# A change to a kernel

A Trainium2 kernel in raw Bass. Each change is traced through the code before it is run; then its result is given, and at the end why.

## The inputs

From the reference program:

~~~python
kernel_name = 'mk_metaformer_d1_conv_nchw768_r4_6ead0f'
~~~

The reference program's inputs, by name, type and shape:

~~~text
x: float32 [8, 192, 16, 16]
L0_conv_Wq: float32 [192, 192]
L0_conv_Wk: float32 [192, 192]
L0_conv_Wv: float32 [192, 192]
L0_conv_Wo_w: float32 [192, 192]
L0_conv_Wo_b: float32 [192]
L0_conv_rel_pos_bias: float32 [12, 225]
L0_conv_rel_coords: int32 [64, 64]
L0_ffn_Ws: float32 [192, 9]
L0_ffn_bs: float32 [9]
L0_ffn_W1: float32 [9, 192, 768]
L0_ffn_b1: float32 [9, 768]
L0_ffn_W2: float32 [9, 768, 192]
L0_ffn_b2: float32 [9, 192]
~~~

## The kernel

This version passes the check below. Parts that the changes do not touch are left out, as marked.

~~~python
from contextlib import ExitStack
import concourse.bass as bass
from concourse import mybir
F32 = mybir.dt.float32
F16 = mybir.dt.float16
I32 = mybir.dt.int32
U32 = mybir.dt.uint32
ALU = mybir.AluOpType
ACT = mybir.ActivationFunctionType
AX = mybir.AxisListType.X
B, C, IMG = 8, 192, 16
WS, NH = 8, 12
HD = C // NH
L = WS * WS
T = 128
# ... lines 16 to 21 left out
TBL = (2 * WS - 1) ** 2
TH = (TBL + 1) // 2
HG = 4
RG = HG * HD
GW = HG * L
HEAD_GROUPS = (0, 2, 1)
NP = NH // 2
PAIRS = [g * HG // 2 + n for g in HEAD_GROUPS for n in range(HG // 2)]
# ... lines 30 to 32 left out
S_SCALE = 1.0 / float(HD) ** 0.5
# ... lines 34 to 48 left out
def packed_transposes(pe, bank, rows, ident16):
    for block in range(4):
        mm = pe.transpose(bank[:, block, :], rows[:, block * 128:(block + 1) * 128], ident16[:, :])
# ... lines 52 to 58 left out
def build(nc, x, Wq, Wk, Wv, Wo_w, Wo_b, rpb, rel, Ws, bs, W1, b1, W2, b2, out):
# ... lines 60 to 62 left out
    b1_rows = nc.dram_tensor("b1_rows", (2, NE, FF), F16, kind="Internal").ap()
    bias_by_head = nc.dram_tensor("bias_by_head", (NH, L, L), F32, kind="Internal").ap()
# ... lines 65 to 128 left out
def attention(nc, g):
# ... lines 130 to 135 left out
    x, Wo_b, rpb, rel, Ws, bs, W1, b1, W2, b2 = (
        g[n] for n in ("x", "Wo_b", "rpb", "rel", "Ws", "bs", "W1", "b1", "W2", "b2"))
    mats = [g["Wq"], g["Wk"], g["Wv"], g["Wo_w"]]
    bias_by_head, b1_rows = g["bias_by_head"], g["b1_rows"]
    VB = 4
    XI = 2
    HOT_E, WATT_E = NE - 6, NE - 2
    SB = 3
    HP = 32
    LG = L // 4
    PR = 2 * HD
    with ExitStack() as ctx:
# ... lines 148 to 160 left out
        sc = sb("sc", [128, SB, NH * L], F32)
# ... lines 162 to 165 left out
        bias = sb("bias", [128, NH * L], F32)
# ... lines 167 to 169 left out
        mask8 = sb("mask8", [128, 2 * HG], F32)
        mask = sb("mask", [128, HG], F32)
        parity = sb("parity", [128, 2], F32)
        tab16 = sb("tab16", [TH, 2, 2, HP], F16)
        minus_row = sb("minus_row", [128, 1], F32)
# ... lines 175 to 179 left out
        mx = sb("mx", [128, 2, NH], F32)
        rden = sb("rden", [128, NH], F32)
# ... lines 182 to 193 left out
        HL = L // 2
        idx = [xhl[:, :, :].rearrange("p t c -> p (t c)")[:, 0:2 * HL * L].bitcast(I32),
            x2_room[:, :, :, :].rearrange("p t b c -> p (t b c)")[:, NT * C - HL * L:NT * C].bitcast(I32)]
        room = xhT[:, :, :, :].rearrange("p t b n -> p (t b n)").bitcast(F32)
        tab = room[0:NH, 0:2 * TH]
# ... lines 199 to 206 left out
        hot = w2flat[0:TH, HOT_E * per_e:HOT_E * per_e + 2 * L * L].rearrange("p (k l m) -> p k l m", k=2, l=L)
        away = sc[:, :, :].rearrange("p s c -> p (s c)").bitcast(F16)[:, 0:2 * HL * L].rearrange(
            "p (i c) -> p i c", i=2)
        bias_rows = pT[:, :, :, :].rearrange("p s n q -> p (s n q)")[:, 0:2 * 8 * L].rearrange(
# ... lines 211 to 221 left out
        idx_loaded = [sem("idx_loaded0"), sem("idx_loaded1")]
        tab_mm = sem("tab_mm")
        small_loaded = sem("small_loaded")
        tab_loaded = sem("tab_loaded")
# ... lines 226 to 233 left out
        consts = sem("consts")
        dve_consts = sem("dve_consts")
        tails_ready = sem("tails_ready")
        wt_mm = sem("wt_mm")
        wt_kept = sem("wt_kept")
        small_hi = sem("small_hi")
# ... lines 240 to 242 left out
        hot_ready = sem("hot_ready")
        bias_mm = sem("bias_mm")
        bias_kept = sem("bias_kept")
        bias_stored = sem("bias_stored")
        away_ready = sem("away_ready")
# ... lines 248 to 298 left out
        PE_PROGRAM = (("weights_to_keys_0", 4), ("x_to_tokens", 0), ("attended_to_channels", 5),
                      ("weights_to_keys_1", 4), ("project_values", 1), ("xh_to_channels", 7),
                      ("output_projection", 5), ("project", 1), ("attend", 4), ("even_scores", 2),
                      ("normed_to_channels", 0), ("logits", 7), ("odd_scores", 2))
        ACT_PROGRAM = (("keep_x", 0), ("keep_attendedT", 5), ("scale_w2", 1), ("keep_values_0", 1), ("cast_w1", 1),
                       ("weightsT_0", 4), ("keep_xhT", 7), ("cast_w2", 1), ("xh_high", XH_LAG), ("keep_queries", 1),
                       ("exponentials", 3), ("keep_normedT", 0), ("scale_w1", 0))
        DVE_PROGRAM = (("add_bias", 3), ("statistics_1", 0), ("row_max", 3), ("keep_values_1", 1), ("weightsT_1", 4),
                       ("xh", XH_LAG), ("normed", 0), ("residual", 5), ("normalise", 4), ("keep_logits", 7),
                       ("head_blocks", 1))
        POOL_PROGRAM = (("softmax_shift", 3), ("split_w1", 2), ("xh_low", 6), ("split_w2", 1))
        STEPS = NT + 1 + max(lag for program in (PE_PROGRAM, ACT_PROGRAM, DVE_PROGRAM, POOL_PROGRAM)
                             for _, lag in program)
        HALVES = 2 * (NE - 1)
        FIRST_SPLIT = 1
        STEPS = max(STEPS, FIRST_SPLIT + HALVES + max(lag for _, lag in POOL_PROGRAM))
        WEIGHT_STAGES = ("scale_w1", "cast_w1", "scale_w2", "cast_w2", "split_w1", "split_w2")
        BIAS_BANKS = (p_s[:, 0:512], p_s[:, 512:1024])
        def values(h):
            return p_v[h * L:(h + 1) * L, 0:C].rearrange("p (w n d) -> p w n d", w=2, n=NP)
        def score_cols(place):
            return slice(place * GW, (place + 1) * GW)
        def stages(step, program, functions):
            by_name = {f.__name__: f for f in functions}
            for name, lag in program:
                if name in WEIGHT_STAGES:
                    half = step - FIRST_SPLIT - lag
                    if 0 <= half < HALVES:
                        by_name[name](half // 2, half % 2)
                elif 0 <= step - lag < NT:
                    by_name[name](step - lag)
        def ahead(stage, t, other):
            names = [name for name, _ in PE_PROGRAM]
# ... lines 332 to 337 stand in the diff
                for half in range(2):
                    sp.dma_start(stage[half * LC:(half + 1) * LC, MIX, :], weights[128:C]).then_inc(loaded, 16)
            def image(b):
                if b >= XI:
                    sp.wait_ge(xT_mm, TPI * (b - XI + 1))
                sp.dma_start(xin[:, b % XI, :, :],
# ... lines 344 to 366 stand in the diff
                sp.dma_start(wsr[place:place + 1, BIAS, :], bs.unsqueeze(0)).then_inc(small_loaded, 16)
            sp.dma_start(b1stage, b1).then_inc(small_loaded, 16)
            for half in range(2):
                sp.dma_start(b2stage[half * ER:half * ER + NE, :], b2).then_inc(small_loaded, 16)
            image(1)
            sp.wait_ge(consts0, 9)
            sp.dma_start(w1s[LC:128, :, BIAS, :], zeros[LC:128, :].unsqueeze(1).to_broadcast([128 - LC, NE, FF])
                         ).then_inc(w1_zeroed, 16)
            def load_main(e):
                if e >= 2:
                    sp.wait_ge(w1_lo, e - 1)
                if e == NE - 1:
                    sp.wait_ge(tail_lo, e)
                sp.dma_start(main_stage(e), W1[e][0:128]).then_inc(main_loaded[e % 2], 16)
            def load_tail(e):
                if e >= 2:
                    sp.wait_ge(tail_lo, e - 1)
                for half in range(2):
                    sp.dma_start(tail_stage(e)[half * LC:(half + 1) * LC, :], W1[e][128:C]
                                 ).then_inc(tail_loaded[e % 2], 16)
            def load_w2(e):
                if e >= 2:
                    sp.wait_ge(w2_lo, 2 * (e - 1))
                if e + 1 >= HOT_E:
                    sp.wait_ge(bias_mm, 1)
                    sp.wait_ge(wt_mm, 4)
                sp.dma_start(w2_stage(e), W2[e].rearrange("(f p) c -> p f c", p=128)).then_inc(w2_loaded[e % 2], 16)
            def copy_tail(e):
                sp.wait_ge(tail_hi, e + 1)
                sp.dma_start(w1s[0:LC, e, BIAS, :], w1s[0:LC, e, MIX, :]
                             ).then_inc(tails_copied if e else first_tail_copied, 16)
            for e in range(2):
# ... lines 399 to 406 stand in the diff
            sp.wait_ge(b1_parked, 16)
            for half in range(2):
                sp.dma_start(w1s[LC + half:LC + half + 1, :, BIAS, :], b1_rows[half:half + 1, :, :]
                             ).then_inc(b1_stored, 16)
            for e in range(2, NE):
                if e + 1 < B:
                    image(e + 1)
                if e < NE - 1:
                    load_main(e)
                    load_w2(e)
                    load_tail(e)
                else:
                    load_w2(e)
                    load_tail(e)
                    load_main(e)
                copy_tail(e - 2)
            copy_tail(NE - 2)
            for i, (a, b) in enumerate(((0, NT - 4), (NT - 4, NT))):
                sp.wait_ge(xh_lo, b)
                sp.wait_ge(tails_ready, 2)
# ... lines 427 to 437 left out
        def gpsimd_part(pool):
# ... lines 439 to 455 left out
            pool.affine_select(out=mask8[:, :], in_=mask8[:, :], compare_op=ALU.is_ge, fill=0.0, base=0,
                               pattern=[[-HD, 2 * HG]], channel_multiplier=1).then_inc(consts0, 1)
            pool.wait_ge(consts0, 14)
            pool.affine_select(out=mask8[:, :], in_=mask8[:, :], compare_op=ALU.is_ge, fill=0.0, base=HD - 1,
                               pattern=[[HD, 2 * HG]], channel_multiplier=-1).then_inc(consts0, 1)
            pool.wait_ge(consts0, 15)
            pool.tensor_tensor(mask[:, :], mask8[:, 0:HG], mask8[:, HG:2 * HG], ALU.add).then_inc(consts0, 1)
            pool.wait_ge(consts0, 16)
            pool.tensor_tensor(parity[:, :], mask[:, 0:2], mask[:, 2:HG], ALU.add).then_inc(consts0, 1)
            pool.iota(minus_row[:, :], [[0, 1]], base=0, channel_multiplier=-1,
# ... lines 466 to 482 left out
            pool.memset(ones16[:, :], 1.0).then_inc(consts, 1)
            def softmax_shift(t):
                pool.wait_ge(s_max, t + 1)
                s = sc[:, t % SB, :].rearrange("p (h m) -> p h m", h=NH)
                pool.tensor_tensor(s, s, mx[:, t % 2, :].unsqueeze(2).to_broadcast([128, NH, L]),
# ... lines 488 to 522 left out
            for step in range(STEPS):
                if step == 4:
                    pool.dma_start(ys[0:NT * T, :].rearrange("(t p) c -> p t c", p=T),
                                   zeros[:, 0:2 * C].bitcast(F32).unsqueeze(1).to_broadcast([128, NT, C])
                                   ).then_inc(ys_zeroed, 16)
                if step < NT + XH_LAG:
                    deviations(step)
                stages(step, POOL_PROGRAM, (softmax_shift, xh_low, split_w1, split_w2))
        def scalar_part(act, tile):
            for i in range(2):
                act.dma_start(idx[i], rel.rearrange("l m -> (l m)")[i * HL * L:(i + 1) * HL * L].unsqueeze(0)
                              .to_broadcast([128, HL * L])).then_inc(idx_loaded[i], 16)
            def keep_weights():
                for m, bank in enumerate((p_qk, p_v, p_t[0], p_t[1])):
                    act.wait_ge(wt_mm, m + 1)
                    by_half = bank[0:CH, 0:2 * C].rearrange("p (k o) -> p k o", k=2)
                    if m == 1:
                        act.activation(wT[:, :, C:C + RG], by_half[:, :, 128:C], ACT.Copy)
                        act.activation(wT[:, :, C + RG:2 * C], by_half[:, :, 0:128], ACT.Copy).then_inc(wt_kept, 1)
                    else:
                        act.activation(wT[:, :, m * C:(m + 1) * C] if m < 3 else woT[0:CH, :, :], by_half, ACT.Copy
                                       ).then_inc(wt_kept, 1)
            def keep_table():
                act.wait_ge(tab_mm, 1)
                act.activation(tab16[:, :, 0, 0:NH], p_s[0:TH, 0:2 * NH].rearrange("p (k h) -> p k h", k=2), ACT.Copy
                               ).then_inc(small_hi, 1)
            def small_weights():
                act.wait_ge(small_loaded, 16 * 10)
# ... lines 551 to 566 stand in the diff
            def keep_normedT(t):
                act.wait_ge(xnT_mm, t + 1)
                if t >= 2:
                    act.wait_ge(qk_mm, t - 1)
                    act.wait_ge(v_mm, t - 1)
                act.activation(xnT[:, t % 2, :, :], p_n[0:CH, 0:2 * T].rearrange("p (k n) -> p k n", k=2),
                               ACT.Copy).then_inc(xnT_ready, 1)
            def keep_queries(t):
                act.wait_ge(qk_mm, t + 1)
                if t >= 2:
# ... lines 577 to 584 stand in the diff
                    act.wait_ge(pv_mm, t - VB + 1)
                if t == 0:
                    act.wait_ge(dve_consts, 11)
                act.activation(v2[0:L, t % VB, :, :, 0, 0:HD], values(0), ACT.Copy).then_inc(v_kept[0], 1)
            def exponentials(t):
                act.wait_ge(s_sub, t + 1)
                act.activation(sc[:, t % SB, :], sc[:, t % SB, :], ACT.Exp).then_inc(p_ready, 1)
            def weightsT_0(t):
                act.wait_ge(pT_mm[0], t + 1)
                if t >= 2:
                    act.wait_ge(pv_mm, t - 1)
                act.activation(pT[:, t % 2, 0:3, :], p_t[0][:, 0:3 * T].rearrange("p (n q) -> p n q", n=3), ACT.Copy
                               ).then_inc(pT_kept[0], 1)
            def keep_attendedT(t):
                act.wait_ge(oT_mm, t + 1)
                if t >= 1:
                    act.wait_ge(wo_mm, t)
                act.activation(oT[0:CH, :, :], p_n[0:CH, 0:2 * T].rearrange("p (k n) -> p k n", k=2),
                               ACT.Copy).then_inc(oT_ready, 1)
            def xh_high(t):
                act.wait_ge(xh_ready, t + 1)
                act.activation(xhl[:, t, C:HW], xhf[:, 128:C], ACT.Copy)
                act.activation(xhl[:, t, 0:C], xhf[:, :], ACT.Copy).then_inc(xh_hi, 1)
            def keep_xhT(t):
# ... lines 609 to 614 left out
                act.activation(xhT[:, t, :, :], p_n[:, 0:2 * T].bitcast(F16).rearrange("p (b n) -> p b n", b=4),
                               ACT.Copy).then_inc(xhT_ready, 1)
            def scale_w1(e, tail):
                if tail:
                    act.wait_ge(tail_loaded[e % 2], 16 * 2 * (e // 2 + 1))
                    act.activation(tail_stage(e), tail_stage(e), ACT.Copy, scale=SF).then_inc(w1_scaled, 1)
                else:
                    act.wait_ge(main_loaded[e % 2], 16 * (e // 2 + 1))
                    if e >= 1:
                        act.wait_ge(w1_lo, e)
                    act.activation(main_stage(e), main_stage(e), ACT.Copy, scale=SF).then_inc(w1_scaled, 1)
            def cast_w1(e, tail):
                act.wait_ge(w1_scaled, 2 * e + tail + 1)
                if tail:
                    act.activation(w1s[:, e, MIX, :], tail_stage(e), ACT.Copy).then_inc(tail_hi, 1)
                else:
                    act.activation(w1s[:, e, HI, :], main_stage(e), ACT.Copy).then_inc(w1_hi, 1)
            def scale_w2(e, half):
                if half == 0:
                    act.wait_ge(w2_loaded[e % 2], 16 * (e // 2 + 1))
                    if e >= 1:
                        act.wait_ge(w2_lo, 2 * e - 1)
                r = slice(half * NF // 2, (half + 1) * NF // 2)
                act.activation(w2_stage(e)[:, r, :], w2_stage(e)[:, r, :], ACT.Copy, scale=SF).then_inc(w2_scaled, 1)
            def cast_w2(e, half):
# ... lines 640 to 650 stand in the diff
                                           keep_attendedT, xh_high, keep_xhT, scale_w1, cast_w1, scale_w2, cast_w2))
                if 0 <= step - DRAIN_STEP < DRAIN:
                    tile(step - DRAIN_STEP)
        def vector_part(dve, tile):
            dve.memset(tab[:, :], 0.0).then_inc(dve_consts, 1)
            dve.memset(wsr[LC:128, BIAS, :], 0.0).then_inc(dve_consts, 1)
            dve.memset(b2stage[:, :], 0.0).then_inc(dve_consts, 1)
            dve.memset(v2[:, 0:2, :, :, :, :], 0.0).then_inc(dve_consts, 1)
            dve.memset(tab16[:, :, :, :], 0.0).then_inc(dve_consts, 1)
            def more_constants():
                dve.memset(v2[:, 2:VB, :, :, :, :], 0.0).then_inc(dve_consts, 1)
                dve.memset(oT[CH:CH + 1, 0, :], 1.0).then_inc(dve_consts, 1)
                dve.wait_ge(dve_consts, 7)
                for h in range(2):
                    for w in range(2):
                        dve.memset(v2[64 * h:64 * h + 64, :, w, :, h, HD], 1.0).then_inc(dve_consts, 1)
            def tails():
                dve.wait_ge(away_ready, 2)
                dve.memset(xhl[:, :, ONE:XW], 0.0).then_inc(tails_ready, 1)
                dve.wait_ge(tails_ready, 1)
                dve.memset(xhl[:, :, ONE:ONE + 2], 1.0).then_inc(tails_ready, 1)
            def table_low():
                dve.wait_ge(small_hi, 1)
                dve.tensor_tensor(tab16[:, :, 1, 0:NH], p_s[0:TH, 0:2 * NH].rearrange("p (k h) -> p k h", k=2),
                                  tab16[:, :, 0, 0:NH], ALU.subtract).then_inc(small_lo, 1)
            def small_weights():
                dve.wait_ge(small_hi, 4)
                dve.wait_ge(consts, 1)
                for lo, src, hi in (
                        (ws16[:, LO, :], wsr[:, HI, :], ws16[:, HI, :]),
                        (ws16[LC:128, MIX, :], wsr[LC:128, MIX, :], ws16[LC:128, MIX, :]),
                        (ws16[LC:LC + 1, BIAS, :], wsr[LC:LC + 1, BIAS, :], ws16[LC:LC + 1, BIAS, :]),
                        (b2s[ER:2 * ER, :], b2stage[ER:2 * ER, :], b2s[ER:2 * ER, :]),
                        (b1hl[:, 1, :], b1stage, b1hl[:, 0, :])):
                    dve.scalar_tensor_tensor(out=lo, in0=src, scalar=SF, in1=hi, op0=ALU.mult,
                                             op1=ALU.subtract).then_inc(small_lo, 1)
                dve.tensor_scalar(pid[ER:2 * ER, :], pid[ER:2 * ER, :], float(-ER), None, ALU.add
                                  ).then_inc(pid_ready, 1)
# ... lines 689 to 700 stand in the diff
                    dve.wait_ge(xnT_mm, t)
                dve.tensor_scalar(blocks(xn[:, :]), x2[:, t], mv[:, t % 2, 0, 0:1], rstd[:, t % 2, 0:1],
                                  ALU.subtract, ALU.mult).then_inc(xn_ready, 1)
            def statistics_1(t):
                dve.wait_ge(x_kept, t + 1)
                dve.bn_stats(stat[:, 0, t % 2, :], x2[:, t]).then_inc(stat1, 1)
                dve.wait_ge(stat1, t + 1)
                dve.bn_aggr(mv[:, t % 2, 0, :], stat[:, 0, t % 2, :]).then_inc(mv1, 1)
            def head_blocks(t):
                dve.wait_ge(qk_mm, t + 1)
                dve.wait_ge(q_kept, t + 1)
                if t >= 2:
                    dve.wait_ge(s_mm, t - 1)
                for dst, keys in ((ka, p_qk[:, 2 * T:3 * T]), (kc, p_qk[RG:2 * RG, T:2 * T])):
                    rows = 128 if dst is ka else RG
                    shape = [rows, 2, 2, L]
                    blk = dve.tensor_tensor(
                        dst[:, t % 2, :, :, :],
                        keys.rearrange("p (w m) -> p w m", w=2).unsqueeze(2).to_broadcast(shape),
                        parity[128 - rows:128, :].unsqueeze(1).unsqueeze(3).to_broadcast(shape), ALU.mult)
                blk.then_inc(kbd_ready, 1)
            def keep_values_1(t):
                dve.wait_ge(v_mm, t + 1)
                if t == 0:
                    dve.wait_ge(dve_consts, 11)
# ... lines 726 to 728 left out
            def add_bias(t):
# ... lines 730 to 735 left out
                dve.scalar_tensor_tensor(out=sc[:, t % SB, :], in0=p_s[:, 0:NH * L], scalar=S_SCALE,
                                         in1=bias[:, :], op0=ALU.mult, op1=ALU.add).then_inc(s_biased, 1)
            def row_max(t):
# ... lines 739 to 741 left out
                dve.tensor_reduce(mx[:, t % 2, :], sc[:, t % SB, :].rearrange("p (h m) -> p h m", h=NH), AX, ALU.max
# ... lines 743 to 749 left out
            def normalise(t):
                dve.wait_ge(pv_mm, t + 1)
                heads = p_v[:, 0:NH * VW].rearrange("p (h d) -> p h d", h=NH)
                if t >= 1:
                    dve.wait_ge(o_norm, t)
                dve.reciprocal(rden[:, :], heads[:, :, HD]).then_inc(rden_ready, 1)
                dve.wait_ge(rden_ready, t + 1)
                if t >= 1:
                    dve.wait_ge(oT_mm, t)
                dve.tensor_tensor(on[:, :].rearrange("p (h d) -> p h d", h=NH), heads[:, :, 0:HD],
                                  rden[:, :].unsqueeze(2).to_broadcast([128, NH, HD]), ALU.mult).then_inc(o_norm, 1)
            def residual(t):
                dve.wait_ge(wo_mm, t + 1)
                dve.scalar_tensor_tensor(out=x2[:, t], in0=blocks(p_x[:, 0:C]), scalar=1.0, in1=x2[:, t],
                                         op0=ALU.mult, op1=ALU.add).then_inc(x2_ready, 1)
                dve.wait_ge(x2_ready, t + 1)
                dve.bn_stats(stat[:, 1, t % 2, :], x2[:, t]).then_inc(stat2, 1)
                dve.wait_ge(stat2, t + 1)
                dve.bn_aggr(mv[:, t % 2, 1, :], stat[:, 1, t % 2, :]).then_inc(mv2, 1)
            def xh(t):
                dve.wait_ge(rstd_ready, t + XH_LAG + 1)
                if t >= 1:
                    dve.wait_ge(xh_hi, t)
                    dve.wait_ge(xh_lo, t)
                dve.tensor_scalar(blocks(xhf[:, :]), x2[:, t], mv[:, t % 2, 1, 0:1], rstd[:, t % 2, 1:2],
                                  ALU.subtract, ALU.mult).then_inc(xh_ready, 1)
# ... lines 776 to 785 stand in the diff
                    small_weights()
                stages(step, DVE_PROGRAM, (statistics_1, normed, head_blocks, keep_values_1, add_bias, row_max,
                                           weightsT_1, normalise, residual, xh, keep_logits))
                if 0 <= step - DRAIN_STEP < DRAIN:
                    tile(step - DRAIN_STEP)
        def tensor_part(pe, tile):
            pe.wait_ge(consts, 1)
            def transpose_weights():
                pe.wait_ge(watt_loaded, 16 * 4)
                for m, bank in enumerate((p_qk, p_v, p_t[0], p_t[1])):
                    for k in range(2):
                        for r in range(2):
# ... lines 798 to 803 stand in the diff
                                      ident[0:NH, 0:NH])
                mm.then_inc(tab_mm, 1)
# ... lines 806 to 812 stand in the diff
                            for j in range(4):
                                first = j * LG + b * LG // 2
                                mm = pe.matmul(bank[HP * j:HP * (j + 1), :], tab16[:, k, a, :],
                                               hot[:, k, first:first + LG // 2, :].rearrange("p l m -> p (l m)"),
                                               start=(k == 0 and a == 0), stop=(k == 1 and a == 1))
                mm.then_inc(bias_mm, 1)
            def bank_read(stage, t, readers):
                for other, read, per_tile in readers:
                    n = ahead(stage, t, other)
                    if n >= 1:
                        pe.wait_ge(read, per_tile * n)
            def x_to_tokens(t):
                b = t // TPI
                pe.wait_ge(x_loaded[b % XI], 16 * (b // XI + 1))
                bank_read("x_to_tokens", t, P_X_READ)
                for k in range(2):
                    cols = xin[:, b % XI, k, (t % TPI) * T:(t % TPI + 1) * T]
                    mm = pe.transpose(p_x[:, k * CH:(k + 1) * CH], cols, ident[0:CH, 0:CH])
                mm.then_inc(xT_mm, 1)
            def normed_to_channels(t):
                pe.wait_ge(xn_ready, t + 1)
                bank_read("normed_to_channels", t, P_N_READ)
                for k in range(2):
                    mm = pe.transpose(to_windows(p_n[0:CH, k * T:(k + 1) * T]), xn[:, k * CH:(k + 1) * CH],
                                      ident[:, :])
                mm.then_inc(xnT_mm, 1)
            def project(t):
                pe.wait_ge(xnT_ready, t + 1)
                if t == 0:
                    pe.wait_ge(wt_kept, 4)
                if t >= 1:
                    pe.wait_ge(q_kept, t)
                    pe.wait_ge(kbd_ready, t)
                for c in range(3):
                    for k in range(2):
# ... lines 848 to 855 stand in the diff
                    pe.wait_ge(wt_kept, 4)
                bank_read("project_values", t, P_V_READ)
                by_parity = wT[:, :, 2 * C:3 * C].rearrange("p k (n h d) -> p k h n d", n=NP, h=2)
                for w in range(2):
                    for k in range(2):
                        for h in range(2):
                            mm = pe.matmul(p_v[h * L:(h + 1) * L, w * CH:(w + 1) * CH],
                                           xnT[:, t % 2, k, w * L:(w + 1) * L], by_parity[:, k, h, :, :],
                                           start=(k == 0), stop=(k == 1))
                mm.then_inc(v_mm, 1)
            def score_pairs(t, odd, done):
                for row, chunk, keys, place in ((0, 0, ka, 0), (RG, 0, ka, 2), (0, 1, kc, 1)):
                    r = slice(row + odd * PR, row + odd * PR + PR)
                    first = place * GW + odd * 2 * L
                    for w in range(2):
                        mm = pe.matmul(p_s[w * L:(w + 1) * L, first:first + 2 * L],
                                       q[r, t % 2, chunk, w * L:(w + 1) * L], keys[r, t % 2, w, :, :],
                                       start=True, stop=True, tile_position=(r.start, w * L))
                mm.then_inc(done, 1)
            def warm(matmuls):
                for _ in range(matmuls):
                    pe.matmul(p_t[1][:, :], ident16[:, :],
# ... lines 878 to 884 stand in the diff
                    pe.wait_ge(bias_kept, 2)
                else:
                    pe.wait_ge(s_biased, t)
                score_pairs(t, 0, s_even)
            def odd_scores(t):
                pe.wait_ge(s_even, t + 1)
                score_pairs(t, 1, s_mm)
            def weights_to_keys(t, h):
                pe.wait_ge(p_ready, t + 1)
                if t >= 1:
                    pe.wait_ge(pT_kept[h], t)
                for n in range(3):
                    pair = 3 * h + n
                    mm = pe.transpose(p_t[h][:, n * T:(n + 1) * T],
                                      sc[:, t % SB, pair * 2 * L:(pair + 1) * 2 * L], ident[:, :])
                mm.then_inc(pT_mm[h], 1)
            def weights_to_keys_0(t):
                weights_to_keys(t, 0)
            def weights_to_keys_1(t):
                weights_to_keys(t, 1)
            def attend(t):
# ... lines 906 to 909 left out
                for n, pair in enumerate(PAIRS):
# ... lines 911 to 915 left out
                if t < 2:
                    warm(2)
# ... lines 918 to 928 left out
                    mm = pe.matmul(p_x[:, 0:C], oT[0:CH + 1 - k, k, :], woT[0:CH + 1 - k, k, :],
                                   start=(k == 0), stop=(k == 1))
                mm.then_inc(wo_mm, 1)
            def xh_to_channels(t):
                pe.wait_ge(xh_lo, t + 1)
                bank_read("xh_to_channels", t, P_N_READ)
                if t == 0:
                    pe.wait_ge(tails_ready, 2)
                bank = p_n[:, 0:2 * T].bitcast(F16).rearrange("p (b n) -> p b n", b=4)
                packed_transposes(pe, bank, xhl[:, t, :], ident16).then_inc(xhT_mm, 1)
            def logits(t):
                pe.wait_ge(xhT_ready, t + 1)
                bank_read("logits", t, P_X_READ)
                if t == 0:
                    pe.wait_ge(small_lo, 6)
                for n, (w, b, rows) in enumerate(PACKED):
                    mm = pe.matmul(p_x[:, 0:NE], xhT[0:rows, t, b, :], ws16[0:rows, w, :], start=(n == 0),
                                   stop=(n == len(PACKED) - 1))
                mm.then_inc(lg_mm, 1)
            P_X_READ = (("x_to_tokens", x_kept, 1), ("output_projection", x2_ready, 1), ("logits", lg_kept, 1))
# ... lines 949 to 957 stand in the diff
                if 0 <= step - DRAIN_STEP < DRAIN:
                    tile(step - DRAIN_STEP)
        return dict(sync=sync_part, gpsimd=gpsimd_part, scalar=scalar_part, vector=vector_part, tensor=tensor_part,
                    p_x=p_x, p_n=p_n, p_qk=p_qk, p_v=p_v, p_s=p_s, p_t=p_t, xhT_ready=xhT_ready, lg_kept=lg_kept,
                    w1_hi=w1_hi, w1_lo=w1_lo, tail_lo=tail_lo, w2_hi=w2_hi, w2_lo=w2_lo,
                    first_tail_copied=first_tail_copied, tails_copied=tails_copied, tail_loaded=tail_loaded, b1_stored=b1_stored, ohc_ready=ohc_ready,
                    s_biased=s_biased, pT_kept=pT_kept, o_norm=o_norm, q_kept=q_kept, kbd_ready=kbd_ready,
                    main_loaded=main_loaded, w2_loaded=w2_loaded, xh_lo=xh_lo, small_lo=small_lo, consts=consts,
                    rows_stored=rows_stored, ys_zeroed=ys_zeroed)
def experts(nc, g, front):
    (ident, ident16, ones16, w1s, w2s,  x2, xhl, xhT, lg, tri, ltm, eio, kio, jio, pmax, omp, etile, xs,
     ys, out) = (
        g[n] for n in ("ident", "ident16", "ones16", "w1s", "w2s", "x2", "xhl", "xhT",
                       "lg", "tri", "ltm", "eio", "kio", "jio", "pmax", "omp", "etile", "xs", "ys", "out"))
    ohc = g["ohc"]
    b2s, pid, w1stage, w2stage, xt = (g[n] for n in ("b2s", "pid", "w1stage", "w2stage", "xt"))
    lane, token1, spare, source, target = (g[n] for n in ("lane", "token1", "spare", "source", "target"))
    HF = NF // 2
    YB, RB, FB = 4, 7, 4
    AHEAD = 7
# ... lines 978 to 996 left out
    with ExitStack() as ctx:
# ... lines 998 to 1122 left out
        def scalar_part(act):
# ... lines 1124 to 1134 left out
            def keep_result(t):
                b = t // TPI
                act.wait_ge(fin_mm, t + 1)
                act.activation(outc[:, b, :, (t % TPI) * T:(t % TPI + 1) * T],
                               p_f[t % 2][0:CH, 0:2 * T].rearrange("p (k n) -> p k n", k=2), ACT.Copy
                               ).then_inc(fin_kept, 1)
            def keep_tokens(j):
# ... lines 1142 to 1144 left out
                act.activation(tokT[:, j % YB, :, :], rows_bank, ACT.Copy).then_inc(tok_kept, 1)
# ... lines 1146 to 1161 left out
        def vector_part(dve):
# ... lines 1163 to 1172 left out
            def choose_experts():
# ... lines 1174 to 1177 left out
                link(dve.tensor_scalar(cand[:, :, :], lg[:, :, :], 0.0, float(NE), ALU.is_lt, ALU.mult))
                link(dve.tensor_tensor(cand[:, :, :], cand[:, :, :], over_tiles(eio[:, :]), ALU.add))
                link(dve.tensor_reduce(expert, cand[:, :, :], AX, ALU.min))
                dve.tensor_tensor(oh[:, :, :], over_tiles(eio[:, :]), by_expert(expert), ALU.is_equal
# ... lines 1182 to 1194 left out
            def own_lanes():
# ... lines 1196 to 1201 left out
                dve.scalar_tensor_tensor(out=own_lane, in0=full, scalar=-float(T), in1=rank, op0=ALU.mult, op1=ALU.add
# ... lines 1203 to 1225 left out
            def mark_lanes(half):
# ... lines 1227 to 1230 left out
                dve.tensor_tensor(at_lane[:, tiles, :], lane[:, :].unsqueeze(1).to_broadcast(wide),
                                  own_lane[:, tiles].unsqueeze(2).to_broadcast(wide), ALU.is_equal
                                  ).then_inc(at_lane_ready, 1)
            def first_tiles():
# ... lines 1235 to 1243 left out
                link(dve.memset(first[:, 0:1], float(NR)))
# ... lines 1245 to 1248 left out
            def carry_tokens():
                table = [128, NT, NR]
                link(dve.tensor_tensor(in_tile[:, :, :], jio[:, :].unsqueeze(1).to_broadcast(table),
                                       own_tile.unsqueeze(2).to_broadcast(table), ALU.is_equal))
                dve.tensor_tensor(carried[:, :, :], in_tile[:, :, :], token1[:, :].unsqueeze(2).to_broadcast(table),
                                  ALU.mult).then_inc(carried_ready, 1)
            def token_numbers():
# ... lines 1256 to 1258 left out
                link(dve.scalar_tensor_tensor(out=padding[:, :], in0=found, scalar=0.0, in1=spare[:, :],
                                              op0=ALU.is_equal, op1=ALU.mult))
                dve.scalar_tensor_tensor(out=target[:, :], in0=found, scalar=-1.0, in1=padding[:, :],
                                         op0=ALU.add, op1=ALU.add).then_inc(target_ready, 1)
            def tile_experts():
# ... lines 1264 to 1268 left out
                link(dve.tensor_scalar(ejf[:, 1, :], ejf[:, 0, :], 1.0, float(NE - 1), ALU.add, ALU.min))
                link(dve.tensor_copy(etile[:, :], ejf[0:1, 1, :]))
                dve.tensor_scalar(ohe[:, :], ejf[:, 1, :], pid[:, 0:1], None, ALU.is_equal).then_inc(ohe_ready, 1)
# ... lines 1272 to 1365 left out
        def tensor_part(pe):
            def hidden(n):
# ... lines 1368 to 1391 left out
                for f in range(NF):
                    for m, (a, b, rows) in enumerate(PACKED):
# ... lines 1394 to 1398 left out
            def outputs(n):
# ... lines 1400 to 1417 left out
                for f in range(NF):
                    if f % HF == 0:
                        pe.wait_ge(h_lo[f // HF], n + 1)
                    for m, (a, b) in enumerate(PASSES):
# ... lines 1422 to 1479 left out
def kernel(**inputs):
# ... lines 1481 to 1490 left out
    for i, (shape, dtype) in enumerate(_OUTS):
# ... lines 1492 to 1497 left out
~~~

## The check

Each version is built for the chip and then run in the instruction-level simulator with its race detector on. The run must end, and the outputs must be finite and agree with the reference within bounds. A version can fail by a data race, a semaphore race, a deadlock, NaN or inf, wrong values, a read of memory that it has not written, or a refusal by the build. The simulator fills memory that was never written with NaN and refuses most reads of bytes that still belong to an earlier tile.

## Change 1, to the kernel above

~~~diff
--- before.py
+++ after.py
@@ -332,6 +332,10 @@
             lags = dict(PE_PROGRAM)
             n = t + lags[stage] - lags[other] + (names.index(other) < names.index(stage))
             return max(0, min(n, NT))
+        def store_bias(queue, j):
+            queue.dma_start(bias_by_head[:, j * LG:(j + 1) * LG, :].rearrange("h l m -> h (l m)"),
+                            bias_rows[HP * j:HP * j + NH, :, :].rearrange("h b c -> h (b c)")
+                            ).then_inc(bias_stored, 16)
         def sync_part(sp):
             def packed(stage, weights, loaded):
                 sp.dma_start(stage[:, HI, :], weights[0:128]).then_inc(loaded, 16)
@@ -344,23 +348,22 @@
                              x[b].rearrange("(k c) i j -> c k (i j)", k=2)).then_inc(x_loaded[b % XI], 16)
             def bias_to_queries():
                 sp.wait_ge(bias_kept, 2)
-                for j in range(4):
-                    sp.dma_start(bias_by_head[:, j * LG:(j + 1) * LG, :].rearrange("h l m -> h (l m)"),
-                                 bias_rows[HP * j:HP * j + NH, :, :].rearrange("h b c -> h (b c)")
-                                 ).then_inc(bias_stored, 16)
+                for j in range(2):
+                    store_bias(sp, j)
                 sp.wait_ge(bias_stored, 16 * 4)
                 for w in range(2):
                     sp.dma_start(bias[w * L:(w + 1) * L, :].rearrange("l (h m) -> l h m", h=NH),
                                  bias_by_head.rearrange("h l m -> l h m")).then_inc(bias_ready, 16)
             image(0)
+            sp.wait_ge(dve_consts, 1)
+            for place, g in enumerate(HEAD_GROUPS):
+                sp.dma_start(tab[place * HG:(place + 1) * HG, 0:TBL], rpb[g * HG:(g + 1) * HG, :]
+                             ).then_inc(tab_loaded, 16)
             for m in range(4):
                 sp.dma_start(watt[:, m, :, :],
                              mats[m].rearrange("(r o) c -> o r c", r=2)).then_inc(watt_loaded, 16)
             sp.dma_start(woT[CH:CH + 1, 0, :], Wo_b.unsqueeze(0)).then_inc(small_loaded, 16)
             sp.wait_ge(dve_consts, 3)
-            for place, g in enumerate(HEAD_GROUPS):
-                sp.dma_start(tab[place * HG:(place + 1) * HG, 0:TBL], rpb[g * HG:(g + 1) * HG, :]
-                             ).then_inc(tab_loaded, 16)
             packed(wsr, Ws, small_loaded)
             sp.dma_start(wsr[0:LC, BIAS, :], Ws[128:C]).then_inc(small_loaded, 16)
             for place in (LC, LC + 1):
@@ -399,8 +402,8 @@
                 load_main(e)
                 load_w2(e)
                 load_tail(e)
+            bias_to_queries()
             image(2)
-            bias_to_queries()
             sp.wait_ge(small_lo, 6)
             sp.wait_ge(w1_zeroed, 16)
             sp.dma_start(b1_rows.rearrange("a e f -> e a f"), b1hl).then_inc(b1_parked, 16)
@@ -551,16 +554,15 @@
                 act.activation(ws16[:, HI:BIAS + 1, :], wsr[:, :, :], ACT.Copy, scale=SF).then_inc(small_hi, 1)
                 act.activation(b2s[:, :], b2stage[:, :], ACT.Copy, scale=SF).then_inc(small_hi, 1)
                 act.activation(b1hl[:, 0, :], b1stage, ACT.Copy, scale=SF).then_inc(small_hi, 1)
-            def away_from_row():
-                act.wait_ge(consts, 1)
-                for i in range(2):
-                    act.wait_ge(idx_loaded[i], 16)
-                    act.activation(away[:, i, :], idx[i], ACT.Identity, bias=minus_row[:, 0:1]
-                                   ).then_inc(away_ready, 1)
+            def away_from_row(i):
+                act.wait_ge(idx_loaded[i], 16)
+                act.activation(away[:, i, :], idx[i], ACT.Identity, bias=minus_row[:, 0:1]).then_inc(away_ready, 1)
             def keep_bias():
                 act.wait_ge(bias_mm, 1)
-                for b, bank in enumerate(BIAS_BANKS):
-                    act.activation(bias_rows[:, b, :], bank, ACT.Copy).then_inc(bias_kept, 1)
+                act.activation(bias_rows[:, 0, :], BIAS_BANKS[0], ACT.Copy).then_inc(bias_kept, 1)
+                act.wait_ge(bias_kept, 2)
+                for j in range(2, 4):
+                    store_bias(act, j)
             def keep_x(t):
                 act.wait_ge(xT_mm, t + 1)
                 act.activation(x2[:, t], blocks(p_x[:, 0:C]), ACT.Copy).then_inc(x_kept, 1)
@@ -577,8 +579,6 @@
                     act.wait_ge(s_mm, t - 1)
                 act.activation(q[:, t % 2, :, :], p_qk[:, 0:2 * T].rearrange("p (c n) -> p c n", c=2), ACT.Copy
                                ).then_inc(q_kept, 1)
-                if t == 0:
-                    keep_bias()
             def keep_values_0(t):
                 act.wait_ge(v_mm, t + 1)
                 if t >= VB:
@@ -640,11 +640,16 @@
                 act.wait_ge(w2_scaled, 2 * e + half + 1)
                 r = slice(half * NF // 2, (half + 1) * NF // 2)
                 act.activation(w2s[:, e, 0, r, :], w2_stage(e)[:, r, :], ACT.Copy).then_inc(w2_hi, 1)
-            away_from_row()
-            for step in range(STEPS):
-                if step == 1:
-                    keep_weights()
-                    keep_table()
+            act.wait_ge(consts, 1)
+            act.activation(rden[:, 0:1], minus_row[:, 0:1], ACT.Identity, bias=minus_row[:, 0:1])
+            away_from_row(0)
+            keep_x(0)
+            keep_table()
+            away_from_row(1)
+            keep_weights()
+            keep_normedT(0)
+            keep_bias()
+            for step in range(1, STEPS):
                 if step == 3:
                     small_weights()
                 stages(step, ACT_PROGRAM, (keep_x, keep_normedT, keep_queries, keep_values_0, exponentials, weightsT_0,
@@ -689,12 +694,14 @@
                 dve.wait_ge(pid_ready, 1)
                 dve.tensor_scalar(ohc[:, :], pid[:, 0:1].to_broadcast([128, T]), 0.0, None, ALU.is_equal
                                   ).then_inc(ohc_ready, 1)
-            def one_hots():
-                for i in range(2):
-                    dve.wait_ge(away_ready, i + 1)
-                    for k in range(2):
-                        dve.tensor_scalar(hot[:, k, i * HL:(i + 1) * HL, :].rearrange("p l m -> p (l m)"),
-                                          away[0:TH, i, :], float(k * TH), None, ALU.is_equal).then_inc(hot_ready, 1)
+            def one_hots(i):
+                dve.wait_ge(away_ready, i + 1)
+                for k in range(2):
+                    dve.tensor_scalar(hot[:, k, i * HL:(i + 1) * HL, :].rearrange("p l m -> p (l m)"),
+                                      away[0:TH, i, :], float(k * TH), None, ALU.is_equal).then_inc(hot_ready, 1)
+            def keep_bias():
+                dve.wait_ge(bias_mm, 1)
+                dve.tensor_copy(bias_rows[:, 1, :], BIAS_BANKS[1]).then_inc(bias_kept, 1)
             def normed(t):
                 dve.wait_ge(rstd_ready, t + 1)
                 if t >= 1:
@@ -776,10 +783,14 @@
             def keep_logits(t):
                 dve.wait_ge(lg_mm, t + 1)
                 dve.tensor_scalar(lg[:, t, :], p_x[:, 0:NE], 1.0 / SF, None, ALU.mult).then_inc(lg_kept, 1)
-            one_hots()
-            for step in range(STEPS):
+            one_hots(0)
+            statistics_1(0)
+            table_low()
+            one_hots(1)
+            normed(0)
+            keep_bias()
+            for step in range(1, STEPS):
                 if step == 1:
-                    table_low()
                     more_constants()
                     tails()
                 if step == 3:
@@ -798,6 +809,7 @@
                             mm = pe.transpose(bank[0:CH, k * C + r * CH:k * C + (r + 1) * CH],
                                               watt[:, m, r, k * CH:(k + 1) * CH], ident[0:CH, 0:CH])
                     mm.then_inc(wt_mm, 1)
+            def transpose_table():
                 pe.wait_ge(tab_loaded, 16 * 3)
                 for k in range(2):
                     mm = pe.transpose(p_s[0:TH, k * NH:(k + 1) * NH], tab[:, k * TH:(k + 1) * TH],
@@ -806,7 +818,6 @@
             def position_bias():
                 pe.wait_ge(hot_ready, 4)
                 pe.wait_ge(small_lo, 1)
-                pe.wait_ge(wt_kept, 4)
                 for b, bank in enumerate(BIAS_BANKS):
                     for k in range(2):
                         for a in range(2):
@@ -848,8 +859,6 @@
                         mm = pe.matmul(p_qk[:, c * T:(c + 1) * T], wT[:, k, c * 128:(c + 1) * 128], xnT[:, t % 2, k, :],
                                        start=(k == 0), stop=(k == 1))
                 mm.then_inc(qk_mm, 1)
-                if t == 0:
-                    position_bias()
             def project_values(t):
                 pe.wait_ge(xnT_ready, t + 1)
                 if t == 0:
@@ -878,7 +887,7 @@
                               ones16[:, :].unsqueeze(1).to_broadcast([128, 4, 128]), start=True, stop=True)
             def even_scores(t):
                 if t == 1:
-                    warm(12)
+                    warm(6)
                 pe.wait_ge(q_kept, t + 1)
                 pe.wait_ge(kbd_ready, t + 1)
                 if t == 0:
@@ -949,9 +958,14 @@
             P_N_READ = (("normed_to_channels", xnT_ready, 1), ("attended_to_channels", oT_ready, 1),
                         ("xh_to_channels", xhT_ready, 1))
             P_V_READ = (("project_values", v_kept[0], 1), ("project_values", v_kept[1], 1), ("attend", o_norm, 1))
-            for step in range(STEPS):
-                if step == 1:
-                    transpose_weights()
+            warm(8)
+            x_to_tokens(0)
+            transpose_table()
+            warm(10)
+            transpose_weights()
+            normed_to_channels(0)
+            position_bias()
+            for step in range(1, STEPS):
                 stages(step, PE_PROGRAM, (x_to_tokens, normed_to_channels, project, project_values, even_scores, odd_scores,
                                           weights_to_keys_0, weights_to_keys_1, attend, attended_to_channels,
                                           output_projection, xh_to_channels, logits))
~~~

### Trace

1. Hunks in diff order.
 - `store_bias(queue, j)`: new helper, reads `bias_rows`, writes `bias_by_head`, adds 16 to `bias_stored`.
 - SP: `bias_to_queries` stores j = 0, 1 only. The `tab` loads move ahead of `watt` behind `dve_consts >= 1` (they stood behind 3). `bias_to_queries` goes before `image(2)`.
 - ACT: `away_from_row(i)` is split. `keep_bias` copies bank 0 only, then stores j = 2, 3. The call inside `keep_queries` goes. There is a new write of `rden[:, 0:1]`. The explicit order is away 0, `keep_x(0)`, `keep_table`, away 1, `keep_weights`, `keep_normedT(0)`, `keep_bias`.
 - DVE: `one_hots(i)` is split, `keep_bias` for bank 1 is new, and the explicit order is hots 0, `statistics_1(0)`, `table_low`, hots 1, `normed(0)`, `keep_bias`.
 - PE: `transpose_table` is split out, `wt_kept >= 4` leaves `position_bias`, which leaves `project(0)`. Warm counts change, with an explicit prologue.

2. Does starting the loops at step 1 drop a stage? Lag-0 stages at step 0 were PE `x_to_tokens` and `normed_to_channels`, ACT `keep_x` and `keep_normedT`, and DVE `statistics_1` and `normed`. All six are called with 0. Weight stages use `half = step - 1 - lag`, negative at step 0. Step 1 calls each with t = 1, and the last step is unchanged. Nothing is lost.

3. Is there a cycle in the prologue? PE transposes x(0). ACT's away 0 needs only `consts` and `idx_loaded`, so `keep_x(0)` follows. DVE's hots 0 needs `away_ready` 1, then statistics need `x_kept` 1. The table goes from `tab_mm` to `keep_table` (`small_hi` 1) to `table_low` (`small_lo` 1). Away 1 feeds hots 1 (`hot_ready` 4). Pool's `deviations(0)` feeds `normed(0)`; its body is left out, but it served the same tile at step 0 before. PE's weight transposes feed `keep_weights`, `xn_ready` 1 feeds `normed_to_channels(0)`, and `bias_mm` then releases both `keep_bias` functions. SP may stop in `bias_to_queries` on `bias_kept`, yet `tab`, `watt` and both first images were issued earlier. No loop of waits is found.

4. Bias store counts: ACT adds 1 to `bias_kept` and DVE adds 1. All waits ask for 2, which needs both, so order does not matter. `bias_stored` gets 2 × 16 from SP and 2 × 16 from ACT, and `wait_ge(bias_stored, 64)` is the full total. The Trainium skill's DMA page says only a full count means the data landed, and here it is the full count of all four stores. `bias_rows` lies in `pT`. Its next writer, `weightsT_0(0)`, comes after scores, which come after `add_bias`; the wait on the loaded bias in `add_bias` is in the omitted lines.

5. PSUM: ACT reads `p_s[:, 0:512]` and DVE reads `p_s[:, 512:1024]`, different 2 KiB banks. Both follow `bias_mm`. `position_bias` overwrites the table transposes in bank 0 after `small_lo >= 1`, which follows `small_hi`, so both table readers are finished. `even_scores(0)` waits for `bias_kept` 2. DVE and ACT may read PSUM, and fp16 results go to SBUF, which is legal.

6. Removed `wt_kept >= 4` in `position_bias`: it writes only `p_s`, while the weights use `p_qk`, `p_v` and `p_t`. `project(0)` still has `pe.wait_ge(wt_kept, 4)`, and `warm(8)` and `warm(10)` write `p_t[1]` before the transposes on the same PE. Later warms follow `project(0)`. Closed by that wait.

7. The `rden` write reads `minus_row` after `consts >= 1`, as the earlier away code did. DVE's `reciprocal` on `rden` follows `pv_mm`, which depends on much later ACT work (`pT_kept`). Ordered. The aliases of idx: idx[1] starts at column 16·192 − 2048 = 1024 of the x2 room, and `keep_x(0)` writes tile 0, 192 columns. `tails` still waits `away_ready` 2 before touching `xhl`. `away` in `sc` is read by DVE before DVE's own `add_bias(0)`.

8. `tab`: DVE's first memset is `tab` and yields `dve_consts` 1. SP waits for 1 before loading rows of it. `wsr` and `b2stage` loads remain behind `dve_consts >= 3`. The new value 1 covers `tab` exactly.

9. `tab16`: who writes it before `keep_table`? DVE's fifth memset, `dve.memset(tab16[:, :, :, :], 0.0).then_inc(dve_consts, 1)`, covers the full tile. ACT's `keep_table` writes `tab16[:, :, 0, 0:NH]`, the same bytes. Its only wait is `act.wait_ge(tab_mm, 1)`. Does anything order memset five before that write?
 - `tab_mm` comes from PE after `tab_loaded` 48, whose SP issue waits for `dve_consts >= 1`. That proves memset one, not memsets two to five.
 - PE before it: `consts`, `x_loaded[0]`. `bank_read` at t = 0 gives n <= 0 for all three P_X readers, so no wait.
 - ACT before it: `consts`, `idx_loaded[0]`, and `xT_mm` 1 in `keep_x(0)`. None is raised by DVE.
 
10. How was it ordered before? The old SP wait of 3 also fell short of 5. But old ACT ran step 0 first, including `keep_normedT(0)`, which waits `xnT_mm` 1, hence `xn_ready` 1 from DVE's `normed(0)`, an instruction after all five memsets. Only then, at step 1, came `keep_table`. Now `keep_table` stands before `keep_normedT(0)`, so that chain is gone. The only remaining route would be Pool's `consts` increment depending on `dve_consts` in omitted lines. The printed Pool constants wait on `consts0` alone, and nothing printed shows such a wait.

11. Timing likely lets the memset finish long before the table transposes, so values may be right. The architecture page says engines are independent and synchronize only through semaphores. The later `small_lo >= 1` protects PE's read, and `table_low` is on DVE behind the memset, but neither orders ACT's write after it. The two writes are left unordered.

12. Weighing: deadlock, semaphore totals, banks and the other aliases close on printed waits. The one open place is the DVE memset of `tab16` against ACT's `keep_table` write. A race detector that follows semaphores should report it early in the run, before any output. The residual doubt is a hidden Pool wait. The forecast is a data race.

Verdict before the run: it fails with a data race (chance of passing: 22 in 100).

### Result

The version failed with a data race.

~~~text
RaceCondition: Single-core race (core 0)
WRITE(tab16) without proper synchronization with prior op WRITE(tab16) which is DVE instruction #5, but this WRITE is only synchronized with DVE instructions through #1.
Prior Instruction I-1805 : DVE Memset out=[dt.uint32@tab16_set:[[64, 113], [1, 64]]] mode=Const constant=0  update:S[dve_consts]++1
Current Instruction I-828 : ACT Activation wait:S[tab_mm]>=1 out=[dt.float16@tab16_set:[[128, 113], [64, 2], [1, 12]]] in=[dt.float32@p_s_set:[[1024, 113], [1, 24]], 0, 1, 0] func=ActivationFunctionType.Copy  update:S[small_hi]++1
~~~

## Trying a fix

Step 9 found it: the current write is `keep_table` on ACT, the prior one DVE's fifth memset, both of `tab16`; "#1" is the `tab` memset behind `tab_loaded`. The repair needs `dve_consts` 5 before that copy; waiting in `keep_table` leaves SP's early loads alone.

~~~diff
--- before.py
+++ after.py
@@ -547,4 +547,5 @@
                                        ).then_inc(wt_kept, 1)
             def keep_table():
+                act.wait_ge(dve_consts, 5)
                 act.wait_ge(tab_mm, 1)
                 act.activation(tab16[:, :, 0, 0:NH], p_s[0:TH, 0:2 * NH].rearrange("p (k h) -> p k h", k=2), ACT.Copy
~~~

The fifth increment belongs to the `tab16` memset, so ACT now writes after it. No cycle arises: DVE's five memsets precede all its waits. Increments 6 to 11 come after `table_low`, which waits for this copy's `small_hi`, so they follow the new wait. `v2` writes already wait for 11 and `wsr` loads for 3. The remaining risk is a second fault that the early stop hid, likely in left-out lines around the new prologue or bias stores. Chance of passing: 83 in 100.

The patched version passed the check.

The passing run confirms the cause and the forecast that `keep_table` needed one wait; the patched version was not run on a chip. The patch cures the fault: `dve_consts` 5 is the first count that covers the `tab16` memset. It gives up only the chance for ACT's copy, and the ACT work behind it, to overlap the early memsets. The reordered prologue and split bias stores stay. No second fault showed in the simulator.

## Why change 1 failed

Two writes of the same bytes on different engines need a semaphore path between them. The rule comes from the message, and the architecture page of the Trainium skill supports it: engines have separate streams and synchronize only through semaphores. Before the change, ACT's `keep_normedT(0)` and PE's `normed_to_channels(0)` both led back to `normed(0)` before the table copy; the change removed both covers.

On a chip a late memset would zero the high half of the table, so the hazard is real. Whether the timing ever allows it is not run.

The trace in hindsight. The forecast was right, and step 9 decided it. Step 10 named the lost chain through `xn_ready` correctly, but only on ACT's side: moving `transpose_table` ahead of `normed_to_channels(0)` on PE was needed too, because otherwise `tab_mm` itself would still follow `xn_ready`. Step 5's "fp16 results" fits the table copies into `tab16` but not the bias copies: `bias_rows` is stored by SP and ACT DMAs into the F32 `bias_by_head`, and such DMAs cannot cast, so it must be fp32. The slip does not touch the verdict, since the copies go to SBUF either way. Step 4 reverses an order: the scores of tile 0 do not come after `add_bias(0)`, which reads them from `p_s`. `weightsT_0(0)` does come after `add_bias(0)`, through the exponentials and the transposes that wait for `p_ready`, so the reuse of `pT` is still ordered if `add_bias` waits for the loaded bias in its left-out lines.

Step 10 left open a Pool wait in omitted lines. The message closes that doubt. Steps 3 and 4 rested partly on left-out bodies (`deviations`, `add_bias`), and step 7 on the unprinted allocation of the x2 room. The patched version differs by one wait and passes, so in the simulator the other places hold. Step 11's view that the memset likely lands first is a guess, not run.

To carry over. When a reorder moves an access, or a stage that its waits lead back to, ahead of other work, follow the remaining waits back to each earlier conflicting access of the same bytes on another engine, and see how far into that engine's program they reach.
